# A change to a kernel

A Trainium2 kernel in Tile for eight cores. Each change is traced through the code before it is run; then its result is given, and at the end why.

## The inputs

From the reference program:

~~~python
kernel_name = 'mk_seq_preln_d1_jaxref_r8_008e20'
~~~

The reference program's inputs, by name, type and shape, before any split over the cores:

~~~text
L0_attn_x: bfloat16 [32, 256, 128]
L0_attn_W_in: bfloat16 [512, 128]
L0_attn_conv_w: bfloat16 [256, 1, 4]
L0_attn_conv_b: bfloat16 [256]
L0_attn_W_gate: bfloat16 [96, 256]
L0_attn_W_delta: bfloat16 [256, 64]
L0_attn_delta_bias: bfloat16 [256]
L0_attn_A_log: bfloat16 [256, 16]
L0_attn_D: bfloat16 [256]
L0_attn_W_out: bfloat16 [128, 256]
L0_ffn_gate_w: bfloat16 [8, 128]
L0_ffn_w_gate: bfloat16 [8, 128, 176]
L0_ffn_w_up: bfloat16 [8, 128, 176]
L0_ffn_w_down: bfloat16 [8, 176, 128]
L0_ffn_sw_gate: bfloat16 [128, 352]
L0_ffn_sw_up: bfloat16 [128, 352]
L0_ffn_sw_down: bfloat16 [352, 128]
~~~

## The kernel

This version passes the check below.

~~~python
import numpy as np
import ml_dtypes
import concourse.bass as bass
from concourse import mybir
from concourse.kernels.custom_comms.mesh import tile_mesh_allgather_device
ALU = mybir.AluOpType
AF = mybir.ActivationFunctionType
BF = mybir.dt.bfloat16
F32 = mybir.dt.float32
AX = mybir.AxisListType.X
CORES = ("core_a", "core_b", "hbm")
GROUPS = [list(range(8))]
H2 = 2
NG = 2
S = 16
E = 8
FE = 176
NF = E * FE
NSH = 352
def input_shard_spec():
    return {"L0_attn_x": (CORES, None, None)}
def kernel(tc, ins, outs):
    nc = tc.nc
    out = outs[0][:, :, :]
    V, G, A, PE, SP = nc.vector, nc.gpsimd, nc.scalar, nc.tensor, nc.sync
    I = {k[3:]: v[(slice(None),) * len(v.shape)] for k, v in ins.items()}
    x_d = I["attn_x"]
    cst = np.zeros((128, 192), np.float32)
    cst[:, :128] = np.eye(128)
    cst[:, 128:] = np.tile(np.eye(64), (2, 1))
    cst_d = nc.inline_tensor(cst.astype(ml_dtypes.bfloat16), name="cst")
    with (
        tc.tile_pool(name="w", bufs=1) as wp,
        tc.tile_pool(name="act", bufs=1) as ap,
        tc.tile_pool(name="rot", bufs=2) as rp,
        tc.tile_pool(name="dr", bufs=1, space=bass.MemoryType.DRAM) as dp,
        tc.tile_pool(name="psx", bufs=2, space=bass.MemoryType.PSUM) as px,
        tc.tile_pool(name="psm", bufs=3, space=bass.MemoryType.PSUM) as pm,
        tc.tile_pool(name="psy", bufs=1, space=bass.MemoryType.PSUM) as py,
    ):
        def mm_bank(name, dt=F32, cols=512):
            return pm.tile([128, cols], dt, name=name, tag="mm")
        xt = [wp.tile([128, 4, 128], BF, name=f"x{g}") for g in range(NG)]
        xgd = x_d.rearrange("n (t b) d -> (n t) (b d)", b=4)
        cs = wp.tile([128, 192], BF, name="cs")
        ident = cs[:, :128]
        win = wp.tile([128, 4, 128], BF, name="win")
        cw = wp.tile([128, 2, 4], BF, name="cw")
        wg_ = wp.tile([96, 256], BF, name="wgate")
        wd_ = wp.tile([128, 2, 64], BF, name="wdelta")
        cols = wp.tile([128, 3, 2], BF, name="cols")
        alog = wp.tile([128, 2, S], BF, name="alog")
        wo_ = wp.tile([128, 256], BF, name="wout")
        gw_ = wp.tile([8, 128], BF, name="gw")
        SP.dma_start(out=xt[0][:].rearrange("p b d -> p (b d)"), in_=xgd[:128])
        A.dma_start(out=cs[:], in_=cst_d[:, :])
        SP.dma_start(out=win[:], in_=I["attn_W_in"].rearrange("(a p) d -> p a d", p=128))
        A.dma_start(out=cw[:], in_=I["attn_conv_w"].rearrange("(a p) o k -> p a (o k)", p=128))
        SP.dma_start(out=alog[:], in_=I["attn_A_log"].rearrange("(a p) s -> p a s", p=128))
        SP.dma_start(out=xt[1][:].rearrange("p b d -> p (b d)"), in_=xgd[128:])
        SP.dma_start(out=wg_[:], in_=I["attn_W_gate"])
        SP.dma_start(out=wd_[:], in_=I["attn_W_delta"].rearrange("(a p) r -> p a r", p=128))
        SP.dma_start(out=gw_[:], in_=I["ffn_gate_w"])
        SP.dma_start(out=wo_[:], in_=I["attn_W_out"])
        for i, nm_ in enumerate(("attn_conv_b", "attn_delta_bias", "attn_D")):
            G.dma_start(out=cols[:, i], in_=I[nm_].rearrange("(a p) -> p a", p=128))
        xr = wp.tile([128, 4, 2, 128], BF, name="xr")
        wg = wp.tile([128, 14 * 128], BF, name="wg")
        wu = wp.tile([128, 14 * 128], BF, name="wu")
        wdn = wp.tile([128, 14, 128], BF, name="wdn")
        def load_late():
            SP.dma_start(out=xr[:].rearrange("p n c d -> p n (c d)"), in_=x_d.rearrange("n (t c) d -> t n (c d)", c=2))
            SP.dma_start(out=wu[:, :NF].rearrange("d (e f) -> d e f", e=E),
                         in_=I["ffn_w_up"].rearrange("e d f -> d e f"))
            SP.dma_start(out=wu[:, NF:NF + NSH], in_=I["ffn_sw_up"])
            for j in range(11):
                for e, z in segs[j]:
                    if z is not None:
                        lo = max(128 * j, e * FE)
                        hi = min(128 * j + 128, (e + 1) * FE)
                        SP.dma_start(out=wuz[:, z, lo - 128 * j:hi - 128 * j],
                                     in_=I["ffn_w_up"][e, :, lo - e * FE:hi - e * FE])
            SP.dma_start(out=wg[:, :NF].rearrange("d (e f) -> d e f", e=E),
                         in_=I["ffn_w_gate"].rearrange("e d f -> d e f"))
            SP.dma_start(out=wg[:, NF:NF + NSH], in_=I["ffn_sw_gate"])
            SP.dma_start(out=wdn[:, :11, :], in_=I["ffn_w_down"].rearrange("e f d -> (e f) d")
                         .rearrange("(j p) d -> p j d", p=128))
            SP.dma_start(out=wdn[:, 11:13, :], in_=I["ffn_sw_down"][:256].rearrange("(j p) d -> p j d", p=128))
            SP.dma_start(out=wdn[:96, 13, :], in_=I["ffn_sw_down"][256:])
        xnT = [ap.tile([128, 2, 259], BF, name=f"xnT{g}") for g in range(NG)]
        u = [ap.tile([128, 2, 2, 256], BF, name=f"u{g}") for g in range(NG)]
        so = [ap.tile([128, 2, 2, 256], BF, name=f"so{g}") for g in range(NG)]
        dl = [ap.tile([128, 2, 2, 256], BF, name=f"dl{g}") for g in range(NG)]
        du = [ap.tile([128, 2, 2, 256], BF, name=f"du{g}") for g in range(NG)]
        duT = [ap.tile([128, 4, 2, 128], BF, name=f"duT{g}") for g in range(NG)]
        dgb = [ap.tile([128, 4, S, 64], BF, name=f"dgb{g}") for g in range(NG)]
        cbc = [ap.tile([128, 2, S, 256], BF, name=f"cbc{g}") for g in range(NG)]
        yg = [ap.tile([128, 2, 256], BF, name=f"yg{n}") for n in range(4)]
        NFB = 20
        fb = [ap.tile([128, 2, 2, 256], BF, name=f"fb{i}") for i in range(NFB)]
        bT = [ap.tile([128, 4, S], BF, name=f"bT{g}") for g in range(NG)]
        npow = wp.tile([128, 4], F32, name="npow")
        colf = wp.tile([128, 3, 2], F32, name="colf")
        wint = wp.tile([128, 4, 256], BF, name="wint")
        wot = wp.tile([128, 2, 128], BF, name="wot")
        wbc = wp.tile([128, 2, 32], BF, name="wbc")
        wz = wp.tile([128, 2, 256], BF, name="wz")
        nega = wp.tile([128, 2, S], F32, name="nega")
        ddiag = wp.tile([128, 2, 128], BF, name="ddiag")
        def ln_stats(src, nb):
            st = rp.tile([128, nb, 6], F32, name="st")
            mv = rp.tile([128, nb, 2], F32, name="mv")
            for b in range(nb):
                V.bn_stats(out=st[:, b, :], in_=src[:, b, :])
            for b in range(nb):
                V.bn_aggr(out=mv[:, b, :], in_=st[:, b, :])
            ve = rp.tile([128, nb], F32, name="ve")
            V.tensor_scalar(out=ve[:], in0=mv[:, :, 1], scalar1=1e-5, scalar2=None, op0=ALU.add)
            rs = rp.tile([128, nb], F32, name="rs")
            G.tensor_tensor(out=rs[:], in0=ve[:], in1=npow[:, :nb], op=ALU.pow)
            return mv, rs
        def normalise(dst, src, mv, rs, nb, eng):
            if eng is A:
                nm = rp.tile([128, nb], F32, name="nm")
                V.scalar_tensor_tensor(out=nm[:], in0=mv[:, :, 0], scalar=-1.0, in1=rs[:], op0=ALU.mult, op1=ALU.mult)
            for b in range(nb):
                if eng is A:
                    A.activation(dst[:, b, :], src[:, b, :], AF.Identity, scale=rs[:, b:b + 1], bias=nm[:, b:b + 1])
                else:
                    V.tensor_scalar(out=dst[:, b, :], in0=src[:, b, :], scalar1=mv[:, b, 0:1], scalar2=rs[:, b:b + 1],
                                    op0=ALU.subtract, op1=ALU.mult)
        wout = wp.tile([128, 2, 128], BF, name="woutT")
        gwc = wp.tile([128, 2, 8], BF, name="gwc")
        wog = wp.tile([128, 2, 2, 8], BF, name="wog")
        xrT = wp.tile([128, 4, 2, 128], BF, name="xrT")
        segs = []
        nsplit = 0
        for j in range(11):
            e0 = (128 * j) // FE
            e1 = (128 * j + 127) // FE
            if e0 == e1:
                segs.append([(e0, None)])
            else:
                segs.append([(e0, nsplit), (e1, nsplit + 1)])
                nsplit += 2
        wuz = wp.tile([128, nsplit, 128], BF, name="wuz")
        gh = wp.tile([8, 2, 128], BF, name="gh")
        def prep_router_rows():
            gs = wp.tile([8, 1], F32, name="gs")
            V.tensor_reduce(out=gs[:], in_=gw_[:], axis=AX, op=ALU.add)
            V.tensor_scalar(out=gs[:], in0=gs[:], scalar1=1.0 / 128, scalar2=None, op0=ALU.mult)
            gf = wp.tile([8, 128], F32, name="gf")
            V.tensor_scalar(out=gf[:], in0=gw_[:], scalar1=gs[:], scalar2=None, op0=ALU.subtract)
            V.tensor_copy(out=gh[:, 0, :], in_=gf[:])
            V.tensor_tensor(out=gh[:, 1, :], in0=gf[:], in1=gh[:, 0, :], op=ALU.subtract)
        def prep_router_T():
            pt = bank("pd", "pt1", BF)
            for i in range(2):
                PE.transpose(pt[:, 256 + 8 * i:264 + 8 * i], gh[:, i, :], ident[:8, :8])
            for a in range(2):
                PE.transpose(pt[:, a * 128:(a + 1) * 128], wo_[:, a * 128:(a + 1) * 128], ident)
            return pt
        def prep_router_evac(pt):
            V.tensor_copy(out=gwc[:], in_=pt[:, 256:272].rearrange("p (i e) -> p i e", i=2))
            V.tensor_copy(out=wout[:], in_=pt[:, :256].rearrange("p (a h) -> p a h", a=2))
        def prep_router():
            prep_router_rows()
            yield
            ptr = prep_router_T()
            yield
            prep_router_evac(ptr)
        def prep_late():
            pw = mm_bank("pw")
            for a in range(2):
                for i in range(2):
                    PE.matmul(pw[:, a * 8:a * 8 + 8], wo_[:, a * 128:(a + 1) * 128], gwc[:, i, :], start=(i == 0), stop=(i == 1))
            yield
            for a in range(2):
                V.tensor_copy(out=wog[:, a, 0, :], in_=pw[:, a * 8:a * 8 + 8])
            for a in range(2):
                V.tensor_tensor(out=wog[:, a, 1, :], in0=pw[:, a * 8:a * 8 + 8], in1=wog[:, a, 0, :], op=ALU.subtract)
            for n in range(4):
                px_ = mm_bank("pxr", BF, 1024)
                for c in range(2):
                    PE.transpose(px_[:, c * 128:(c + 1) * 128], xr[:, n, c, :], ident)
                A.copy(xrT[:, n].rearrange("p c t -> p (c t)"), px_[:, :256])
                yield
        def spread_b(eng, g, s0, s1, bs=range(4)):
            n = s1 - s0
            for b in bs:
                eng.tensor_tensor(out=dgb[g][:, b, s0:s1],
                                  in0=cs[:, 128:].unsqueeze(1).broadcast_to([128, n, 64]),
                                  in1=bT[g][:, b, s0:s1].unsqueeze(2).broadcast_to([128, n, 64]), op=ALU.mult)
        def quarter(t, b):
            return t.rearrange("p q (t b) -> p b (q t)", b=4)[:, b, :]
        zero = wp.tile([128, 512], BF, name="zero")
        def bank(tag, name, dt=F32):
            pool, bufs = {"mm": (pm, 3), "x": (px, 2), "y": (py, 2), "pd": (py, 1)}[tag]
            return pool.tile([128, 512 if dt is F32 else 1024], dt, name=name, tag=tag, bufs=bufs)
        def input_stage():
            V.memset(zero[:], 0.0)
            V.memset(npow[:], -0.5)
            wps = bank("pd", "warm")
            def warm(n):
                for _ in range(n):
                    PE.matmul(wps[:], zero[:, :128], zero[:], start=True, stop=True)
            warm(9)
            G.memset(xnT[0][:, :, 0:3], 0.0)
            G.memset(xnT[1][:, :, 0:3], 0.0)
            for i in range(8):
                G.memset(fb[i][:, :, :, 0:1], 0.0)
            G.memset(wg[:, NF + NSH:], 0.0)
            G.memset(wu[:, NF + NSH:], 0.0)
            G.memset(wdn[96:, 13, :], 0.0)
            A.activation(nega[:], alog[:], AF.Exp)
            dmy = rp.tile([128, 1], F32, name="dmy")
            A.activation(dmy[:], zero[:, 0:1], AF.Silu)
            cwf = rp.tile([128, 2, 4], F32, name="cwf")
            dg = []
            for a in range(2):
                d_ = rp.tile([128, 4, 128], BF, name="dgk")
                dg.append(d_)
            def wint_diag(a):
                for k in range(4):
                    V.tensor_scalar(out=dg[a][:, k, :], in0=ident, scalar1=cwf[:, a, k:k + 1], scalar2=None, op0=ALU.mult)
            def wint_mm(a):
                ps = bank("mm", "ps_wint")
                PE.matmul(ps[:], win[:, a, :], dg[a][:].rearrange("p k h -> p (k h)"), start=True, stop=True)
                return ps[:].rearrange("p (k h) -> p k h", k=4)
            tp = bank("y", "tpx", BF)
            def to_hidden(g, xn):
                o = tp[:, 512 * g:512 * g + 512]
                for b in range(4):
                    PE.transpose(o[:, b * 128:(b + 1) * 128], xn[:, b, :], ident)
                (A.copy if g == 0 else V.tensor_copy)(xnT[g][:, :, 3:].rearrange("p q (t b) -> p q b t", b=4),
                                                      o.rearrange("p (b q t) -> p q b t", b=4, q=2))
            mv0, rs0 = ln_stats(xt[0], 4)
            V.tensor_copy(out=cwf[:], in_=cw[:])
            wint_diag(0)
            G.tensor_copy(out=colf[:], in_=cols[:])
            G.tensor_scalar(out=nega[:], in0=nega[:], scalar1=-1.0, scalar2=0.0, op0=ALU.mult, op1=ALU.add)
            pt2 = bank("y", "pt2", BF)
            for a in range(2):
                PE.transpose(pt2[:, 512 + a * 128:512 + (a + 1) * 128], win[:, 2 + a, :], ident)
            pw0 = wint_mm(0)
            A.copy(wint[:, :, 0:128], pw0)
            warm(2)
            xn0 = rp.tile([128, 4, 128], BF, name="xn", bufs=1)
            normalise(xn0, xt[0], mv0, rs0, 4, V)
            to_hidden(0, xn0)
            wint_diag(1)
            pw1 = wint_mm(1)
            A.copy(wint[:, :, 128:256], pw1)
            for a in range(2):
                PE.transpose(pt2[:64, a * 128:(a + 1) * 128], wd_[:, a, :], ident)
            for a in range(2):
                PE.transpose(pt2[:, 256 + a * 96:256 + a * 96 + 96], wg_[:, a * 128:(a + 1) * 128], ident[:96, :96])
            wdt = wp.tile([64, 256], BF, name="wdt")
            A.copy(wdt[:], pt2[:64, :256])
            mv1, rs1 = ln_stats(xt[1], 4)
            G.memset(wuz[:], 0.0)
            for i in range(8, NFB):
                G.memset(fb[i][:, :, :, 0:1], 0.0)
            conv(0, 0, "x")
            conv_act(0, 0)
            V.tensor_copy(out=wot[:], in_=pt2[:, 512:768].rearrange("p (a h) -> p a h", a=2))
            V.tensor_copy(out=wbc[:], in_=pt2[:, 256:448].rearrange("p (a h) -> p a h", a=2)[:, :, 64:96])
            psd = bank("mm", "psd")
            for a in range(2):
                PE.matmul(psd[:, a * 256:(a + 1) * 256], wg_[:64, a * 128:(a + 1) * 128], wdt[:], start=True, stop=True)
            V.tensor_copy(out=wz[:], in_=psd[:].rearrange("p (a h) -> p a h", a=2))
            conv(0, 1, "x")
            conv_act(0, 1)
            xn1 = rp.tile([128, 4, 128], BF, name="xn", bufs=1)
            normalise(xn1, xt[1], mv1, rs1, 4, V)
            to_hidden(1, xn1)
            warm(2)
            for a in range(2):
                V.tensor_scalar(out=ddiag[:, a, :], in0=ident, scalar1=colf[:, 2, a:a + 1], scalar2=None, op0=ALU.mult)
            delta(0, "x")
            pc = c_mm(0)
            pb = b_mm(0)
            softplus(0)
            delta_u(0, 0)
            transpose_du(0, 0, "pd", evac=False)
            bc_evac(0, pb, pc)
            spread_b(V, 0, 0, 2)
            transpose_evac(0, 0)
            spread_b(G, 0, 2, 4)
            spread_b(G, 0, 6, 10)
            load_late()
        pus = {}
        def conv(g, a, tag, ks=range(4)):
            if (g, a) not in pus:
                pus[g, a] = bank(tag, "pu")
            pu = pus[g, a]
            for k in ks:
                PE.matmul(pu[:], wint[:, k, a * 128:(a + 1) * 128], xnT[g][:, :, k:k + 256],
                          start=(k == 0), stop=(k == 3))
        def conv_act(g, a):
            A.activation(u[g][:, a].rearrange("p q t -> p (q t)"), pus.pop((g, a))[:], AF.Silu, bias=colf[:, 0, a:a + 1])
        pzs = {}
        def delta(g, tag, ms=(0, 1)):
            for m in ms:
                pz = bank(tag, "pz")
                for a in range(2):
                    PE.matmul(pz[:], wz[:, a, m * 128:(m + 1) * 128], u[g][:, a].rearrange("p q t -> p (q t)"),
                              start=(a == 0), stop=(a == 1))
                pzs[g, m] = pz
        def delta_u(g, m):
            V.tensor_tensor(out=du[g][:, m], in0=dl[g][:, m], in1=u[g][:, m], op=ALU.mult)
        def softplus(g, ms=(0, 1)):
            for m in ms:
                A.activation(dl[g][:, m].rearrange("p q t -> p (q t)"), pzs[g, m][:], AF.Softplus, bias=colf[:, 1, m:m + 1])
        def c_mm(g):
            pc = bank("mm", "pc")
            for a in range(2):
                PE.matmul(pc[:S, :], wbc[:, a, 16:32], u[g][:, a].rearrange("p q t -> p (q t)"), start=(a == 0), stop=(a == 1))
            return pc
        def b_mm(g):
            pb = bank("mm", "pb")
            for b in range(4):
                for a in range(2):
                    PE.matmul(pb[:, b * S:(b + 1) * S], quarter(u[g][:, a], b), wbc[:, a, :16],
                              start=(a == 0), stop=(a == 1))
            return pb
        def bc_evac(g, pb, pc):
            csb = rp.tile([S, 2, 256], BF, name="csb")
            (V.tensor_copy if g == 0 else A.copy)(csb[:], pc[:S, :].rearrange("p (q t) -> p q t", q=2))
            V.tensor_copy(out=bT[g][:], in_=pb[:, :64].rearrange("p (b s) -> p b s", b=4))
            cdr = dp.tile([2, S, 256], BF, name=f"cdr{g}")
            SP.dma_start(out=cdr[:, :, :].rearrange("q s t -> s q t"), in_=csb[:])
            for i in range(4):
                for q in range(2):
                    SP.dma_start(out=cbc[g][:, q, 4 * i:4 * i + 4],
                                 in_=cdr[q, 4 * i:4 * i + 4].unsqueeze(0).broadcast_to([128, 4, 256]))
        def outgate(g, tags=("mm", "mm")):
            for a in range(2):
                po = bank(tags[a], "po")
                PE.matmul(po[:], wot[:, a, :], xnT[g][:, :, 3:], start=True, stop=True)
                A.activation(so[g][:, a].rearrange("p q t -> p (q t)"), po[:], AF.Silu)
        tds = {}
        def transpose_du(g, a, tag, evac=True):
            td = bank(tag, "td", BF)
            for b in range(4):
                PE.transpose(td[:, b * 128:(b + 1) * 128], quarter(du[g][:, a], b), ident)
            tds[g, a] = td
            if evac:
                transpose_evac(g, a)
        def transpose_evac(g, a):
            td = tds.pop((g, a))
            V.tensor_copy(out=duT[g][:, :, a, :], in_=td[:, :512].rearrange("p (b h) -> p b h", b=4))
        def first_group():
            spread_b(V, 0, 4, 6)
            yield
            delta_u(0, 1)
            yield
            transpose_du(0, 1, "pd")
            yield
            for s0 in (10, 12, 14):
                spread_b(G, 0, s0, s0 + 2)
                yield
                yield
            yield from prep_router()
        def second_group():
            for a in range(2):
                conv(1, a, "mm", (0, 1))
                yield
                conv(1, a, "mm", (2, 3))
                yield
            conv_act(1, 0)
            conv_act(1, 1)
            yield
            outgate(0, ("mm", "pd"))
            yield
            delta(1, "mm", (0,))
            yield
            delta(1, "mm", (1,))
            outgate(1, ("mm", "pd"))
            softplus(1)
            hold[0] = False
            yield
            pb = b_mm(1)
            yield
            pc = c_mm(1)
            yield
            bc_evac(1, pb, pc)
            yield
            todo = [(V, s0, b0) for s0 in (0, 2) for b0 in (0, 2)] + [(G, s0, b0) for s0 in range(4, 16, 2) for b0 in (0, 2)]
            def piece(i):
                e, s0, b0 = todo[i]
                spread_b(e, 1, s0, s0 + 2, (b0, b0 + 1))
            piece(4)
            yield
            piece(5)
            yield
            for m in range(2):
                delta_u(1, m)
                yield
                transpose_du(1, m, "mm", evac=False)
                piece(6 + m)
                yield
                transpose_evac(1, m)
            for i in (0, 1, 2, 3):
                piece(8 + i)
                piece(i)
                yield
            for i in (12, 13, 14, 15):
                piece(i)
                yield
        hold = [True]
        fs = {}
        ORDER = [[(a, sp) for blk in range(2) for a in range(2) for sp in range(4 * blk, 4 * blk + 4)],
                 [(a, sp) for a in range(2) for sp in range(8)]]
        def exps(g):
            for i, (a, sp) in enumerate(ORDER[g]):
                f = fb[(16 * g + i) % NFB]
                fs[g, a, sp] = f
                for s in range(2):
                    q = slice(0, 1) if g == 0 and i >= SPLIT else slice(0, 2)
                    A.activation(f[:, q, s, 1:], dl[g][:, a, q, 1:], AF.Exp,
                                 scale=nega[:, a, 2 * sp + s:2 * sp + s + 1])
                    yield
            done[g] = True
        def exps_rest():
            for i, (a, sp) in enumerate(ORDER[0]):
                if i >= SPLIT:
                    for s in range(2):
                        A.activation(fs[0, a, sp][:, 1, s, 1:], dl[0][:, a, 1, 1:], AF.Exp,
                                     scale=nega[:, a, 2 * sp + s:2 * sp + s + 1])
                        yield
        SPLIT = 11
        done = [False, False]
        chunks = [(n, a, sp) for n in range(4) for a, sp in ORDER[n // 2]]
        K = len(chunks)
        xbs, chs, yps = {}, {}, {}
        def emit_x(k):
            n, a, sp = chunks[k]
            g, q = divmod(n, 2)
            xb = px.tile([128, 2, 256], F32, name="xb", tag="x")
            if k < 34:
                PE.matmul(xb[:].rearrange("p s t -> p (s t)")[:, :256], ident, zero[:, :256], start=True, stop=True)
            for b in range(4):
                PE.matmul(xb[:].rearrange("p s (t b) -> p s b t", b=4)[:, :, b, :], duT[g][64 * q:64 * q + 64, b, a, :],
                          dgb[g][64 * q:64 * q + 64, b, 2 * sp:2 * sp + 2, :], start=True, stop=True)
            xbs[k] = xb
        def emit_scan(k):
            n, a, sp = chunks[k]
            g, q = divmod(n, 2)
            hs = rp.tile([128, 2, 256], BF, name="hs", bufs=5)
            V.tensor_tensor_scan(out=hs[:].rearrange("p s t -> p (s t)"),
                                 data0=fs[g, a, sp][:, q].rearrange("p s t -> p (s t)"),
                                 data1=xbs.pop(k)[:].rearrange("p s t -> p (s t)"),
                                 initial=0.0, op0=ALU.mult, op1=ALU.add)
            ch = rp.tile([128, 2, 256], BF, name="ch", bufs=5)
            (V if k >= K - 2 or k in (4, 5, 6, 8, 9) or (19 < k < 37 and k % 5 == 2) else G).tensor_tensor(out=ch[:], in0=hs[:], in1=cbc[g][:, q, 2 * sp:2 * sp + 2], op=ALU.mult)
            chs[k] = ch
        def emit_y(k):
            n, a, sp = chunks[k]
            g, q = divmod(n, 2)
            if sp == 0:
                yps[n, a] = py.tile([128, 256], F32, name="yp", tag="y", bufs=2)
                PE.matmul(yps[n, a][:], ddiag[:, a, :], u[g][:, a, q, :], start=True, stop=False)
            ch = chs.pop(k)
            for s in range(2):
                PE.matmul(yps[n, a][:], ident, ch[:, s, :], start=False, stop=(sp == 7 and s == 1))
        def emit_yg(k):
            n, a, sp = chunks[k]
            if sp == 7:
                g, q = divmod(n, 2)
                V.tensor_tensor(out=yg[n][:, a], in0=yps.pop((n, a))[:], in1=so[g][:, a, q], op=ALU.mult)
        R = {}
        def router(n, mode):
            fast = mode == "fast"
            pace = {"fast": {0: 1, 1: 1, 4: 1, 6: 1}, "late": {1: 1, 4: 1, 6: 1, 13: 1},
                    "slow": {1: 2, 2: 1, 3: 1, 4: 3, 5: 1, 6: 1, 7: 1, 8: 1, 9: 1, 10: 1, 11: 1, 12: 1, 13: 1},
                    "mid": {1: 2, 2: 1, 4: 3, 5: 1, 6: 1, 7: 1, 9: 1, 11: 1, 13: 1}}[mode]
            pp = mm_bank("p1")
            p1 = pp[:, :256].rearrange("p (b d) -> p b d", d=128)
            pl = pp[:, 256:272]
            def project(part):
                for i in part:
                    for c in range(2):
                        if i == 0:
                            PE.matmul(p1[:, c, :], ident, xr[:, n, c, :], start=(c == 0), stop=False)
                        else:
                            PE.matmul(p1[:, c, :], ygc(n)[:, i - 1, c, :], wout[:, i - 1, :], start=False, stop=False)
            def logits(part):
                for k in part:
                    for c in range(2):
                        for i in range(2):
                            lhs, rhs = (xrT[:, n, c, :], gwc[:, i, :]) if k == 0 else (ygc(n)[:, k - 1, c, :], wog[:, k - 1, i, :])
                            PE.matmul(pl[:, c * 8:c * 8 + 8], lhs, rhs, start=False, stop=(k == 2 and c == 1 and i == 1))
            project((0, 1))
            logits((0, 1))
            for _ in range(pace.get(0, 0)):
                yield
            project((2,))
            logits((2,))
            lr = pl.rearrange("p (b e) -> p b e", e=8)
            if mode in ("slow", "mid"):
                x1 = rp.tile([128, 2, 128], F32, name="x1", bufs=1)
                ls = rp.tile([128, 2, 8], F32, name="ls")
                A.copy(x1[:], p1)
                A.copy(ls[:], lr)
                p1, lr = x1, ls
            for _ in range(pace.get(1, 0)):
                yield
            st = rp.tile([128, 2, 6], F32, name="st2")
            mv = rp.tile([128, 2, 2], F32, name="mv2")
            for b in range(2):
                V.bn_stats(out=st[:, b, :], in_=p1[:, b, :])
            mx = rp.tile([128, 2, 8], F32, name="mx")
            if not fast:
                for b in range(2):
                    V.max(out=mx[:, b, :], in_=lr[:, b, :])
            for _ in range(pace.get(2, 0)):
                yield
            for b in range(2):
                V.bn_aggr(out=mv[:, b, :], in_=st[:, b, :])
            xn = rp.tile([128, 2, 128], BF, name="xn2")
            mk = rp.tile([128, 2, 8], F32, name="mk")
            if not fast:
                V.tensor_tensor(out=mk[:], in0=lr[:], in1=mx[:, :, 1:2].broadcast_to([128, 2, 8]), op=ALU.is_ge)
            for _ in range(pace.get(3, 0)):
                yield
            ve = rp.tile([128, 2], F32, name="ve2")
            V.tensor_scalar(out=ve[:], in0=mv[:, :, 1], scalar1=1e-5, scalar2=4.0, op0=ALU.add, op1=ALU.mult)
            rh = rp.tile([128, 2], F32, name="rh")
            G.tensor_tensor(out=rh[:], in0=ve[:], in1=npow[:, :2], op=ALU.pow)
            if fast:
                for b in range(2):
                    V.max(out=mx[:, b, :], in_=lr[:, b, :])
                for b in range(2):
                    V.tensor_scalar(out=xn[:, b, :], in0=p1[:, b, :], scalar1=mv[:, b, 0:1], scalar2=None, op0=ALU.subtract)
                V.tensor_tensor(out=mk[:], in0=lr[:], in1=mx[:, :, 1:2].broadcast_to([128, 2, 8]), op=ALU.is_ge)
            for _ in range(pace.get(4, 0)):
                yield
            hb = rp.tile([128, 2], F32, name="hb")
            V.scalar_tensor_tensor(out=hb[:], in0=mx[:, :, 0], scalar=-1.0, in1=rh[:], op0=ALU.mult, op1=ALU.mult)
            th = rp.tile([128, 2, 8], F32, name="th")
            for b in range(2):
                A.activation(th[:, b, :], lr[:, b, :], AF.Tanh, scale=rh[:, b:b + 1], bias=hb[:, b:b + 1])
            if fast:
                dgr = rp.tile([128, 2, 128], BF, name="dgr", bufs=1)
                for b in range(2):
                    V.tensor_scalar(out=dgr[:, b, :], in0=ident, scalar1=rh[:, b:b + 1], scalar2=2.0, op0=ALU.mult, op1=ALU.mult)
            else:
                r2 = rp.tile([128, 2], F32, name="r2")
                V.tensor_scalar(out=r2[:], in0=rh[:], scalar1=2.0, scalar2=None, op0=ALU.mult)
            for _ in range(pace.get(5, 0)):
                yield
            if not fast:
                nm = rp.tile([128, 2], F32, name="nm2")
                V.scalar_tensor_tensor(out=nm[:], in0=mv[:, :, 0], scalar=-1.0, in1=r2[:], op0=ALU.mult, op1=ALU.mult)
                for b in range(2):
                    A.activation(xn[:, b, :], p1[:, b, :], AF.Identity, scale=r2[:, b:b + 1], bias=nm[:, b:b + 1])
            for _ in range(pace.get(6, 0)):
                yield
            xT = rp.tile([128, 256], BF, name="xT")
            om = rp.tile([128, 2, 8], F32, name="om")
            if fast:
                tp = mm_bank("tp2")
                for b in range(2):
                    PE.matmul(tp[:, b * 128:(b + 1) * 128], xn[:, b, :], dgr[:, b, :], start=True, stop=True)
            else:
                tp = mm_bank("tp2", BF, 1024)
                for b in range(2):
                    PE.transpose(tp[:, b * 128:(b + 1) * 128], xn[:, b, :], ident)
                A.copy(xT[:], tp[:, :256])
            if fast:
                A.copy(xT[:], tp[:, :256])
            V.tensor_scalar(out=om[:], in0=th[:], scalar1=-1.0, scalar2=1.0, op0=ALU.mult, op1=ALU.add)
            for _ in range(pace.get(7, 0)):
                yield
            V.reciprocal(out=om[:], in_=om[:])
            for _ in range(pace.get(8, 0)):
                yield
            ee = rp.tile([128, 2, 2, 8], F32, name="ee")
            V.scalar_tensor_tensor(out=ee[:, 1], in0=om[:], scalar=-0.5, in1=mk[:], op0=ALU.add, op1=ALU.mult)
            V.tensor_scalar(out=ee[:, 0], in0=om[:], scalar1=-0.5, scalar2=None, op0=ALU.add)
            for _ in range(pace.get(9, 0)):
                yield
            zz = rp.tile([128, 2, 2], F32, name="zz")
            V.tensor_reduce(out=zz[:], in_=ee[:], axis=AX, op=ALU.add)
            for _ in range(pace.get(10, 0)):
                yield
            den = rp.tile([128, 2], F32, name="den")
            V.scalar_tensor_tensor(out=den[:], in0=zz[:, 0, :], scalar=1e-20, in1=zz[:, 1, :], op0=ALU.mult, op1=ALU.add)
            for _ in range(pace.get(11, 0)):
                yield
            V.reciprocal(out=den[:], in_=den[:])
            for _ in range(pace.get(12, 0)):
                yield
            cm = rp.tile([128, 2, 8], BF, name="cm")
            V.scalar_tensor_tensor(out=cm[:], in0=ee[:, 1], scalar=2.5, in1=den[:].unsqueeze(2).broadcast_to([128, 2, 8]),
                                   op0=ALU.mult, op1=ALU.mult)
            R[n] = (xT[:], cm)
            for _ in range(pace.get(13, 0)):
                yield
            if mode in ("slow", "mid"):
                tcm = mm_bank("tcm", BF, 1024)
                for b in range(2):
                    PE.transpose(tcm[:8, b * 128:(b + 1) * 128], cm[:, b, :], ident)
                cmT = rp.tile([8, 256], BF, name="cmT")
                A.copy(cmT[:], tcm[:8, :256])
                cmd = dp.tile([8, 256], BF, name=f"cmd{n}")
                SP.dma_start(out=cmd[:], in_=cmT[:])
                R["cmd", n] = cmd
                yield
        def warm(k):
            wps = bank("y", "warm")
            for _ in range(k):
                PE.matmul(wps[:], zero[:, :128], zero[:], start=True, stop=True)
        def ygc(n):
            return yg[n][:].rearrange("p a (t c) -> p a c t", c=2)
        def experts(n, mode):
            xT, cm = R[n]
            sgs, ups = {}, {}
            xc = rp.tile([128, 8, 256], BF, name="xc", bufs=2)
            hT = rp.tile([128, 14, 256], BF, name="hT")
            pds = []
            def start_down():
                pds.append(bank("pd", "pd")[:, :256].rearrange("p (c d) -> p c d", c=2))
                dst = pds[0]
                for c in range(2):
                    PE.matmul(dst[:, c, :], ident, xr[:, n, c, :], start=(c == 0), stop=False)
                for i in range(2):
                    for c in range(2):
                        PE.matmul(dst[:, c, :], ygc(n)[:, i, c, :], wout[:, i, :], start=False, stop=False)
            def gate(jp):
                pg = mm_bank("pg")
                for i in range(2):
                    j = 2 * jp + i
                    PE.matmul(pg[:, i * 256:(i + 1) * 256], wg[:, j * 128:(j + 1) * 128], xT, start=True, stop=True)
                sg = rp.tile([128, 512], BF, name="sg", bufs=7)
                A.activation(sg[:], pg[:], AF.Silu)
                sgs[jp] = sg
            def up(jp, evac=True, tag="mm"):
                pu = bank(tag, "pup")
                for i in range(2):
                    j = 2 * jp + i
                    o = pu[:, i * 256:(i + 1) * 256]
                    if j >= 11:
                        PE.matmul(o, wu[:, j * 128:(j + 1) * 128], xT, start=True, stop=True)
                    else:
                        for z_, (e, z) in enumerate(segs[j]):
                            w = wu[:, j * 128:(j + 1) * 128] if z is None else wuz[:, z, :]
                            PE.matmul(o, w, xc[:, e, :], start=(z_ == 0), stop=(z_ == len(segs[j]) - 1))
                if evac:
                    us = rp.tile([128, 512], BF, name="us", bufs=3)
                    A.copy(us[:], pu[:])
                    pu = us
                ups[jp] = pu
            def glu(jp, eng=V):
                eng.tensor_tensor(out=hT[:, 2 * jp:2 * jp + 2, :].rearrange("p j t -> p (j t)"), in0=sgs.pop(jp)[:],
                                  in1=ups.pop(jp)[:], op=ALU.mult)
            def down(*jps):
                for jp in jps:
                    for c in range(2):
                        for j in (2 * jp, 2 * jp + 1):
                            PE.matmul(pds[0][:, c, :], hT[:, j, c * 128:(c + 1) * 128], wdn[:, j, :], start=False,
                                      stop=(j == 11 and c == 1))
            def weights(e, tag="mm"):
                pcb = bank(tag, "pcb")
                for i in range(2):
                    for c in range(2):
                        PE.matmul(pcb[:, (2 * i + c) * 128:(2 * i + c + 1) * 128],
                                  cm[:, c, e + i:e + i + 1].broadcast_to([128, 128]), ident, start=True, stop=True)
                return pcb[:].rearrange("p (e t) -> p e t", e=2)
            def weigh(eng, e0, e1, w):
                eng.tensor_tensor(out=xc[:, e0:e1], in0=xT.unsqueeze(1).broadcast_to([128, e1 - e0, 256]), in1=w, op=ALU.mult)
            if mode == "tail":
                cw = rp.tile([128, 8, 256], BF, name="cmb", bufs=1)
                gate(6)
                gate(0)
                up(6, False, "x")
                gate(1)
                gate(2)
                w0 = weights(0, "y")
                start_down()
                glu(6)
                w2 = weights(2, "y")
                weigh(V, 0, 2, w0)
                A.copy(cw[:, 4:6], weights(4, "x"))
                weigh(V, 2, 4, w2)
                up(0, False, "x")
                A.copy(cw[:, 6:8], weights(6, "y"))
                up(1, False, "y")
                glu(0)
                weigh(G, 4, 5, cw[:, 4:5])
                weigh(G, 5, 6, cw[:, 5:6])
                gate(3)
                weigh(V, 6, 8, cw[:, 6:8])
                glu(1)
                up(2, False, "x")
                gate(4)
                glu(2)
                down(6)
                up(3, True, "y")
                gate(5)
                up(4, False, "x")
                up(5, True, "y")
                down(0, 1)
                glu(3)
                glu(4)
                glu(5)
                down(2, 3, 4, 5)
            else:
                cmb = rp.tile([128, 8, 256], BF, name="cmb", bufs=1)
                def spread_w(e):
                    A.copy(cmb[:, e:e + 2], weights(e))
                def wv(e0, e1):
                    weigh(V, e0, e1, cmb[:, e0:e1])
                def wg1(e):
                    weigh(G, e, e + 1, cmb[:, e:e + 1])
                if mode == "mid":
                    SP.dma_start(out=cmb[:], in_=R["cmd", n][:, :].unsqueeze(0).broadcast_to([128, 8, 256]))
                    steps = [
                        (gate, 6, gate, 0),
                        (up, 6, gate, 1),
                        (glu, 6, gate, 2),
                        (wv, (0, 3), wg1, 3, wg1, 4, gate, 3),
                        (up, 0, up, 1, wg1, 5, gate, 4),
                        (up, 2, glu, 0, glu, 1, wg1, 6, gate, 5),
                        (up, 3, glu, 2, wg1, 7),
                        (up, 4, glu, 3),
                        (up, 5, glu, 4),
                        (start_down, (), glu, 5),
                        (down, (6, 0)),
                        (down, (1, 2, 3)),
                        (down, (4, 5)),
                    ]
                else:
                    steps = [
                        (spread_w, 0, spread_w, 2, gate, 6),
                        (spread_w, 4, spread_w, 6, wv, (0, 2), gate, 0),
                        (up, 6, wv, (2, 4), wg1, 4, wg1, 5, gate, 1),
                        (up, 0, glu, 6, gate, 2, gate, 3, wg1, 6, wg1, 7),
                        (up, 1, up, 2, glu, 0),
                        (up, 3, glu, 1, glu, 2, gate, 4, gate, 5),
                        (up, 4, glu, 3),
                        (up, 5, glu, 4, start_down, (), down, (6, 0)),
                        (glu, 5),
                        (down, (1, 2, 3, 4, 5)),
                    ]
                for i, st_ in enumerate(steps):
                    for fn, arg in zip(st_[::2], st_[1::2]):
                        fn(*(arg if isinstance(arg, tuple) else (arg,)))
                    if i + 1 < len(steps):
                        yield
            res = rp.tile([128, 2, 128], BF, name="res")
            A.copy(res[:], pds[0])
            every = rp.tile([128, 8, 256], BF, name="every", bufs=1)
            tile_mesh_allgather_device(tc, every[:], res[:].rearrange("p c d -> p (c d)"), "R p f -> S p R f",
                                       replica_groups=GROUPS)
            SP.dma_start(out=out.rearrange("(r n) (t c) d -> n t r (c d)", n=4, c=2)[n], in_=every[:])
        def middle(n):
            yield from router(n, ("slow", "mid")[n])
            while not done[1]:
                yield
            yield from experts(n, "mid")
        def third():
            yield from router(2, "late")
            yield from experts(2, "late")
        def run(gen):
            for _ in gen:
                pass
        ET = mybir.EngineType
        with tc.manual_schedule(engines={ET.DVE, ET.Activation, ET.PE, ET.Pool}):
            input_stage()
            ex0 = exps(0)
            def later():
                yield from exps_rest()
                yield from exps(1)
            ex1 = later()
            def step(gen, n):
                for _ in range(n):
                    next(gen, None)
            step(ex0, 4)
            emit_x(0)
            BURST = 9
            side = []
            starts = {0: [first_group()], BURST: [second_group()], 15: [prep_late()], 21: [middle(0)], 35: [middle(1)], 51: [third()]}
            LAG = 3
            for k in range(K):
                if k + 1 < K:
                    emit_x(k + 1)
                for _ in range(2):
                    if next(ex0, True) is True and not hold[0]:
                        next(ex1, None)
                emit_scan(k)
                if k >= LAG:
                    emit_y(k - LAG)
                if k >= LAG + 1:
                    emit_yg(k - LAG - 1)
                if k == K - 1:
                    for j in range(K - LAG, K):
                        emit_y(j)
                side += starts.get(k, [])
                for gen in list(side):
                    try:
                        next(gen)
                    except StopIteration:
                        side.remove(gen)
                if k == K - 2:
                    last = router(3, "fast")
                    next(last)
            emit_yg(K - 1)
            next(last)
            next(last)
            for gen in side:
                run(gen)
            run(last)
            run(experts(3, "tail"))
~~~

## The check

Each version is built for the chip and then run in the instruction-level simulator with its race detector on. The run must end, and the outputs must be finite and agree with the reference within bounds. A version can fail by a data race, a semaphore race, a deadlock, NaN or inf, wrong values, a read of memory that it has not written, or a refusal by the build. The simulator fills memory that was never written with NaN and refuses most reads of bytes that still belong to an earlier tile. Tile gives a tile its slot at its first write; tiles of one tag take their slots in the order in which the code first writes them, while other ready work may be reordered; a deadlock over slots is found when the kernel is built.

## Change 1, to the kernel above

~~~diff
--- before.py
+++ after.py
@@ -373,12 +373,15 @@
             yield
             outgate(0, ("mm", "pd"))
             yield
+            yield
+            outgate(1, ("mm", "pd"))
             delta(1, "mm", (0,))
             yield
             delta(1, "mm", (1,))
-            outgate(1, ("mm", "pd"))
             softplus(1)
             hold[0] = False
+            yield
+            yield
             yield
             pb = b_mm(1)
             yield
@@ -396,16 +399,16 @@
             yield
             for m in range(2):
                 delta_u(1, m)
+                piece(6 + m)
                 yield
                 transpose_du(1, m, "mm", evac=False)
-                piece(6 + m)
+                piece(2 * m)
                 yield
                 transpose_evac(1, m)
-            for i in (0, 1, 2, 3):
-                piece(8 + i)
-                piece(i)
-                yield
-            for i in (12, 13, 14, 15):
+                piece(2 * m + 1)
+                piece(8 + m)
+                yield
+            for i in range(10, 16):
                 piece(i)
                 yield
         hold = [True]
@@ -781,7 +784,7 @@
             emit_x(0)
             BURST = 9
             side = []
-            starts = {0: [first_group()], BURST: [second_group()], 15: [prep_late()], 21: [middle(0)], 35: [middle(1)], 51: [third()]}
+            starts = {0: [first_group()], BURST: [second_group()], 20: [prep_late()], 25: [middle(0)], 35: [middle(1)], 51: [third()]}
             LAG = 3
             for k in range(K):
                 if k + 1 < K:
~~~

### Trace

1. Hunks in order.
 - Hunk 1 (`second_group`, front): `outgate(1, ("mm", "pd"))` moves ahead of `delta(1, "mm", (0,))`, with one extra `yield` before it and two more after `hold[0] = False`. It touches PSUM tags "mm" and "pd", `so[1]`, `dl[1]` and the release of `ex1`.
 - Hunk 2 (`second_group`, back): the order of `piece(i)` changes. It touches `dgb[1]`, `du[1]`, `duT[1]` and "mm" tile `td`.
 - Hunk 3: `prep_late` starts at k=20 (was 15), `middle(0)` at 25 (was 21). It touches `xrT`, `wog`, `x1`, `cmb`, `xc`, `hT`, `sg`, `us`, `every` and the "mm"/"pd" banks.

2. Clock of `second_group`, one segment per k from `BURST = 9`. k=9..12 are the conv halves and k=13 both `conv_act`. k=14 is `outgate(0)` and k=15 empty. k=16 is `outgate(1)` and `delta(1, m=0)`. k=17 is `delta(1, m=1)`, `softplus(1)` and `hold[0] = False`. k=18 and 19 are empty. k=20 `b_mm`, 21 `c_mm`, 22 `bc_evac`, 23 `piece(4)`, 24 `piece(5)`. For m=0: k=25 `delta_u` and piece 6, k=26 `transpose_du` and piece 0, k=27 evac and pieces 1, 8. For m=1: k=28 piece 7, k=29 piece 2, k=30 evac and pieces 3, 9. k=31..36 are pieces 10..15.

3. Are all 16 pieces still emitted once? `todo` holds 4 V entries plus 6×2 G entries, 16 in all. The calls give 4,5,6,0,1,8,7,2,3,9,10..15: each index once.

4. Does any `emit_x` read `dgb[1]` or `duT[1]` before it is written? Chunk 32+sp is emitted at the top of iteration 31+sp, before that iteration's side work. sp=0 at k=31 needs pieces 0,1 (26, 27) and the a=0 evac (27). sp=1 at 32 needs 2,3 (29, 30). sp=2 at 33 needs 4,5. sp=3 at 34 needs 6,7 (25, 28). sp=4 at 35 needs 8,9 (27, 30). sp=5 at 36 needs 10,11 (31, 32). sp=6 at 37 needs 12,13 (33, 34). sp=7 at 38 needs 14,15 (35, 36). Chunk 40 at k=39 needs the a=1 evac (30). Every read follows its writes, the tightest by two iterations.

5. Are the decay factors in time after the later `hold`? `ex0` gives 4+2 per k and ends after k=13. From k=18 two `ex1` steps run per k. `exps_rest` has 5×2=10 steps, k=18..22; its first reader is chunk 27 at k=27. `exps(1)` writes pair i at k=23+i, and chunk 32+i scans at k=32+i. Ring reuse: i=4 writes `fb[0]` at k=27, last read by chunk 16 at k=16; i=15 writes `fb[11]` at k=38, last read by chunk 27. `dl[1]` was written at k=17. `done[1]` becomes true at k=39. `cbc[1]` is loaded from k=22, first read at k=32.

6. "mm" has 3 slots. `pu(1,0)` and `pu(1,1)` end at k=13. At k=16 `po` is consumed at once and `pz` waits for k=17. At k=20 `pb` and `pw` are live; at k=21 `pc` makes three. Is `pxr` at k=21 a fourth? `prep_late` first evacuates `pw` (`wog[:, a, 0, :]` and the subtract), so a slot is free. Even if it had to wait for `pb`, the V copy into `bT` at k=22 is preceded on V only by `emit_scan(21)`'s successors, of which scan 22 needs `xb` 22, issued on PE before `pxr`. No cycle arises. `td` (26–27, 29–30) is the only "mm" tile used in those iterations.

7. "pd" has one slot: `pt1` k=10–11, `po` at 14 and 16, each consumed by its Silu in the same segment.

8. `prep_late` from k=20: `pw` at 20, `wog` and xrT[0] at 21, xrT[1..3] at 22..24. `middle(0)` reads `xrT[:, 0]` and `wog` at k=25. `gwc` is written at k=11 by `prep_router`. `yg[0]` is complete at k=19 (chunk 15 plus 4).

9. `middle(0)` router: slow pace yields 2+1+1+3+9=16, plus one after the `cmd` DMA, k=25..41. `x1` has `bufs=1`: is it still live when `middle(1)` writes its own at k=35? Its last read, `A.activation(xn[:, b, :], p1[:, b, :], ...)`, follows 8 yields, hence k=33. That is two iterations clear. Other router tags have two slots for two routers; the third router starts at 51.

10. `experts(0)` starts at k=42 (`done[1]` already true), steps at 42..54. `middle(1)`'s router has 12+1 yields from 35, so its experts run 48..60. They now overlap for seven iterations.
 - `cmb`, one slot: the last read by n=0 is `wg1, 7` at step 6, k=48. `middle(1)` loads it at k=48, and `side` holds `middle(0)` first, so the read precedes the write.
 - `sg`, 7 slots: n=1's gates at 48 (two), 49..53 take slots whose `glu` ran at 44, 47, 47, 48, 49, 50, 51. All are earlier.
 - `us`, 3 slots: k=48 `up 3` after glu 0,1 (47). k=49 `up 4`, glu 3, then n=1's `up 6`. k=50 `up 5` is the third live tile, its slot freed by glu 3 at 49. n=1's next ups come at 52, after glu 5 at 51.
 - `xc`: n=0 ends at k=50, n=1 writes at 51, n=2 takes the first slot at 56. `hT`: n=0 ends at 54, n=2 writes at 58.
 - `xT`: n=0's last read is `up(5)` (j=11) at k=50; the third router writes at 54.
 - "pd": n=0 holds it 51..54, n=1 57..60, n=2 from 62. Disjoint.

11. The third router holds `pp` in "mm" 51..53. `middle(0)` in those iterations runs only glu, `start_down` and `down`, which use no "mm" slot, so it adds no pressure.

12. `every` (`bufs=1`): the gathers fall at k=54 and 60, then the third's after. The body of `tile_mesh_allgather_device` is not printed; calls keep the order 0,1,2,3.

13. `PE` accumulation: `pd` and `pp` keep one `start=True` per bank at their first matmul. The Trainium skill's PSUM page says that flag clears the written bits of the whole bank on the quadrants that the matmul writes; no second group opens in these banks while they are in use.

14. Weighing: no read precedes its write and no tag exceeds its slots in program order. The riskiest new access is n=1's DMA into `cmb` at k=48, closed by `for gen in list(side)` running `middle(0)`'s `wg1, 7` first; next is `x1`, closed at k=33. The remaining doubt is the unseen gather. The forecast is a pass.

Verdict before the run: it passes the check (chance of passing: 88 in 100).

### Result

The version passed the check.

## Why change 1 passed

A near version read memory that it had not written, or went out of bounds:

~~~text
concourse.bass_interp.WorkerFailure: Worker process crashed during simulation: 1 (exit code 1), 2 (exit code 1), 3 (exit code 1), 4 (exit code 1), 5 (exit code 1), 6 (exit code 1), 7 (exit code 1), 8 (exit code 1)
Worker 1 raised RuntimeError: Attempt to read data for sbuf tensor dgb1_155 (id: 34) accessed memory that's uninitialized
(The other workers' errors are in this exception's `raised`, and on stderr.)
~~~

From that version to this one:

~~~diff
--- before.py
+++ after.py
@@ -400,14 +400,14 @@
             for m in range(2):
                 delta_u(1, m)
+                piece(6 + m)
                 yield
                 transpose_du(1, m, "mm", evac=False)
-                piece(6 + m)
+                piece(2 * m)
                 yield
                 transpose_evac(1, m)
-            for i in (0, 1, 2, 3):
-                piece(8 + i)
-                piece(i)
-                yield
-            for i in (12, 13, 14, 15):
+                piece(2 * m + 1)
+                piece(8 + m)
+                yield
+            for i in range(10, 16):
                 piece(i)
                 yield
~~~

It holds because `emit_x` reads a `dgb[1]` slice only after the code has written it. Tile orders accesses as the code emits them, so a write emitted after a read cannot supply that read.

The place that decides is chunk 33, which ties with chunk 39 for the smallest margin; its `emit_x(k + 1)` runs at the top of k=32. It reads `dgb[g][64 * q:64 * q + 64, b, 2 * sp:2 * sp + 2, :]` with sp=1, which needs pieces 2 and 3. Now `piece(2 * m)` and `piece(2 * m + 1)` with m=1 emit them at k=29 and k=30, two iterations ahead.

The near version kept the old loop `for i in (0, 1, 2, 3)` on the delayed clock. There pieces 0 to 3 fall at k=29, 30, 31 and 32. Piece 3 is side work of k=32, after that iteration's `emit_x(33)`. `b` 2 and 3 of s 2 and 3 are then unwritten.

The message names `dgb1_155` as uninitialized. It does not name the chunk; by recount chunk 33 is the only one whose pieces come late. The same loop stands in the first passing kernel, protected by the earlier clock: piece 3 came there at k=29. The rule comes from the code's emission order and from the message.

The trace in hindsight. The forecast was right. Step 4 decided it: it paired each chunk's `emit_x` with its pieces and found a margin of two iterations, at sp=1 (30 against 32) and sp=7 (36 against 38). Step 2 supplied the clock. The `cmb` order at k=48, the `sg`, `us` and `x1` reuse and the "mm" rotation raised no complaint in the simulator. Step 12 rested on the unprinted body of `tile_mesh_allgather_device`; the pass settles that doubt for the simulator only, and the chip was not run.

To carry over. When a change delays a generator that fills a tile piece by piece, recount for every piece the iteration that writes it against the top-of-loop call that first reads it, especially where that call runs one chunk ahead and before the side work.
